# A change to a kernel

A Trainium2 kernel in raw Bass. Each change is traced through the code before it is run; then its result is given, and at the end why.

## The inputs

From the reference program:

~~~python
kernel_name = 'mk_gnn_resnorm_d4_gnn_r16_31a1ea'
~~~

The reference program's inputs, by name, type and shape:

~~~text
x: float32 [3125, 64]
src: int32 [103125]
dst: int32 [103125]
edge_attr_16: float32 [103125, 16]
edge_type_16: int32 [103125]
edge_type_4: int32 [103125]
edge_weight1: float32 [103125, 1]
L0_gnn_We: float32 [16, 64]
L0_gnn_be: float32 [64]
L0_gnn_W1: float32 [64, 64]
L0_gnn_b1: float32 [64]
L0_gnn_W2: float32 [64, 64]
L0_gnn_b2: float32 [64]
L1_gnn_We1: float32 [64, 128]
L1_gnn_as_e1: float32 [8, 16]
L1_gnn_ad_e1: float32 [8, 16]
L1_gnn_b_e1: float32 [128]
L1_gnn_bn1_g: float32 [128]
L1_gnn_bn1_b: float32 [128]
L1_gnn_We2: float32 [128, 256]
L1_gnn_as_e2: float32 [8, 32]
L1_gnn_ad_e2: float32 [8, 32]
L1_gnn_b_e2: float32 [32]
L1_gnn_Wd1: float32 [32, 128]
L1_gnn_as_d1: float32 [8, 16]
L1_gnn_ad_d1: float32 [8, 16]
L1_gnn_b_d1: float32 [128]
L1_gnn_bn2_g: float32 [128]
L1_gnn_bn2_b: float32 [128]
L1_gnn_Wd2: float32 [128, 512]
L1_gnn_as_d2: float32 [8, 64]
L1_gnn_ad_d2: float32 [8, 64]
L1_gnn_b_d2: float32 [64]
L2_gnn_W: float32 [4, 64, 64]
L2_gnn_b: float32 [4, 64]
L2_gnn_w_ih: float32 [192, 64]
L2_gnn_w_hh: float32 [192, 64]
L2_gnn_b_ih: float32 [192]
L2_gnn_b_hh: float32 [192]
L3_gnn_weight: float32 [16, 64, 64]
~~~

## The kernel

This version passes the check below. Parts that the changes do not touch are left out, as marked.

~~~python
from contextlib import ExitStack
import concourse.bass as bass
from concourse import mybir
ALU = mybir.AluOpType
ACT = mybir.ActivationFunctionType
AX = mybir.AxisListType.X
F32 = mybir.dt.float32
I32 = mybir.dt.int32
BF16 = mybir.dt.bfloat16
FP16 = mybir.dt.float16
N, E, D = 3125, 103125, 64
NB = 25
NP = NB * 128
ACW = NP + 128
NS = 31
NS2 = 26
HALF = 50
NT = 806
NTP = 812
NQ = (NT + 3) // 4
SP, SL = 116, 896
K = 13
KR = 2 * K + 2
NG = NT // K
BIG = 1.0e30
CHP = [(c, min(512, NP - c)) for c in range(0, NP, 512)]
CHUNKS = [(0, 4), (4, 4), (8, 4), (12, 1)]
NC_ = len(CHUNKS)
SW = 128 * NS
KG = 16
GR = [(c, min(KG, NT - c)) for c in range(0, NT, KG)]
NGR = len(GR)
# ... lines 33 to 38 stand in the diff
    def one(self):
        self.sent += self.step
        return self.sem, self.step
    def now(self):
        return self.sem, self.sent
    def next(self):
        self.taken += self.step
        return self.sem, self.taken
def build(nc, I, out):
    with ExitStack() as ctx:
        ctx.enter_context(nc.allow_non_contiguous_dma(reason="bias columns"))
        v, a, t, g, s = nc.vector, nc.scalar, nc.tensor, nc.gpsimd, nc.sync
        def sb(name, shape, dt=F32):
            return ctx.enter_context(nc.sbuf_tensor(name, shape, dt))
        def sig(name):
            return Sig(ctx.enter_context(nc.semaphore(name)))
        def dsig(name):
            return Sig(ctx.enter_context(nc.semaphore(name)), 16)
        def dram(name, shape, dt=F32):
            return nc.dram_tensor(name, shape, dt).ap()
        ps = [ctx.enter_context(nc.psum_tensor(f"ps{i}", [128, 512], F32)) for i in range(8)]
        V, A, T = sig("dve_done"), sig("act_done"), sig("pe_done")
        t2v, t2a, a2v = sig("pe_for_dve"), sig("pe_for_act"), sig("act_for_dve")
# ... lines 62 to 65 left out
        srcT = sb("srcT_s", [128, NT], I32)
        dstT = sb("dstT_s", [128, NT], I32)
        rel = sb("rel", [128, NT])
        ns = sb("ns", [SP, SL])
        dst0 = sb("dst0", [128, 7], I32)
        start = sb("start", [128, NB], I32)
        xn = sb("xn", [128, NB, D])
        pool = sb("pool", [128, NP + 1600 + 18716])
        xT = pool[:, 0:NP]
        wl = pool[:, NP:NP + 1600]
        arena = pool[:, NP + 1600:NP + 1600 + 18716]
        ACC = sb("ACC", [128, 5 * SPL])
        acc4 = ACC[:, 0:4 * ACW].rearrange("p (i n) -> p i n", i=4)
# ... lines 79 to 82 left out
        idx16 = acc4[:, 1, 1536:1536 + NT].bitcast(I32)
        ew = acc4[:, 1, 1536 + NT:1536 + 2 * NT]
# ... lines 85 to 88 left out
        endT = sb("endT", [128, NT])
        small = sb("small", [128, 240])
        onec = sb("onec", [128, 1])
        cfl = sb("cfl", [SP, 2])
        aux = sb("aux", [128, 2 * SP])
        frow = aux[0:8, :].rearrange("p (a q) -> p a q", a=2)
        tile_no = sb("tile_no", [128, 21], I32)
        tile_no, dst_before, tile_slot = (tile_no[:, 7 * j:7 * j + 7] for j in range(3))
        relS = small[:, 208:240]
        winS = aux[0:1, 100:132].bitcast(I32)
        rel2, pidx, win2 = pool[:, 21830:21830 + NS2], pool[:, 21860:21861], pool[0:1, 21870:21870 + NS2].bitcast(I32)
        need, tick = pool[0:1, 21900:21900 + NS2].bitcast(I32), pool[0:1, 21930:21990]
        first2, low = aux[:, 0:NB].bitcast(I32), aux[:, NB:2 * NB].bitcast(I32)
        tile_flag = aux[:, 50:64].rearrange("p (j k) -> p j k", k=2)
        ne = arena[0:SP, 9000:9000 + SL]
        dstS = arena[0:SP, 0:SL + 2].bitcast(I32)
        srcS = arena[0:SP, 4000:4000 + SL].bitcast(I32)
        brow = arena[0:1, 2000:2000 + NT]
        cb = arena[0:SP, 3000:3016]
        ws = arena[0:SP, 8000:8000 + SL]
        sf, sa_, sb_ = (arena[0:SP, 5000 + SL * j:5000 + SL * (j + 1)] for j in range(3))
# ... lines 110 to 113 left out
        key_d = dram("key_d", (SP, SL))
        flag_d = dram("flag_d", (4096, 2))
        cidx = arena[:, 17500:17500 + NT].bitcast(I32)
        keyT, cmul = (ACC[:, 3 * SPL + NT * j:3 * SPL + NT * (j + 1)] for j in range(2))
        cval = arena[:, 18306:18306 + 403].bitcast(FP16)
        et4 = arena[:, 11622:11622 + NT].bitcast(I32)
        ctmp = arena[:, 12428:12428 + NT].bitcast(I32)
        dlow = arena[:, 15750:15750 + SL].bitcast(I32)
        ctil = arena[:, 13234:13234 + NT].bitcast(I32)
        et4S = arena[0:SP, 14040:14040 + SL].bitcast(I32)
        zero = arena[:, 14950:15750].bitcast(FP16)
        types_in, key_out = dsig("types_in"), dsig("key_out")
        rows_in = [dsig("key_rows0_in"), dsig("key_rows1_in")]
        filled, flag0, flagged, counted = dsig("cnt_filled"), dsig("flag_zeroed"), dsig("flagged"), dsig("counted")
        late = [dsig("late_counts0"), dsig("late_counts1")]
        late_done = sig("late_chunks_done")
        counts_ready = sig("counts_ready")
        lists, srcs_in, next_in = dsig("lists_in"), dsig("srcS_in"), dsig("next_in")
        srcT_in = dsig("srcT_in")
        seg_d = dram("seg_d", (NGR, 128, 129))
        slot_d = dram("slot_d", (1, 4352))
        zeroed = dsig("edge_d_zeroed")
        mark = {}
# ... lines 137 to 146 left out
        HALVES = ((0, 403), (403, NT))
        def vector_scan(dst, src, back, init):
            v.wait_ge(*V.now())
            if back:
                v.tensor_tensor_scan(out=rv(dst), data0=rv(ne[:, :]), data1=rv(src), initial=init,
                                     op0=ALU.mult, op1=ALU.add).then_inc(*V.one())
            else:
                v.tensor_tensor_scan(out=dst, data0=ns[:, :], data1=src, initial=init,
                                     op0=ALU.mult, op1=ALU.add).then_inc(*V.one())
        def vector_carry(ends, back):
            er, cr = small[0:1, 0:SP], small[0:1, SP:2 * SP]
            res, cmp_ = small[0:SP, 232:233], small[0:SP, 236:237]
# ... lines 159 to 162 left out
            v.tensor_copy(er, ps[5][0:1, 0:SP]).then_inc(*V.one())
            v.memset(cr[:, SP - 1:SP] if back else cr[:, 0:1], 0.0).then_inc(*V.one())
            v.wait_ge(*V.now())
            if back:
                v.tensor_tensor_scan(out=rv(cr[:, 0:SP - 1]), data0=rv(frow[0:1, 1, 1:SP]), data1=rv(er[:, 1:SP]),
                                     initial=0.0, op0=ALU.mult, op1=ALU.add).then_inc(*V.one())
            else:
                v.tensor_tensor_scan(out=cr[:, 1:SP], data0=frow[0:1, 0, 0:SP - 1], data1=er[:, 0:SP - 1],
# ... lines 171 to 173 left out
            v.tensor_copy(res, ps[6][0:SP, 0:1]).then_inc(*V.one())
            return res
        def vector_prep():
            v.memset(ones[:, :], 1.0).then_inc(*V.one())
            v.memset(onec[:, :], 1.0).then_inc(*V.one())
            v.memset(ACC[:, 0:ACW], 0.0).then_inc(*V.one())
            v.memset(ACC[:, ACW:ACW + 8 * NTP], -BIG).then_inc(*V.one())
            v.memset(ACC[:, ACW + 8 * NTP:ACW + 8 * NTP + 64], 1.0).then_inc(*V.one())
# ... lines 182 to 200 left out
            for k in range(2):
                v.tensor_copy(cb[:, 8 * k:8 * k + 8], cfl[:, k:k + 1].to_broadcast([SP, 8])).then_inc(*V.one())
            mark["cb"] = V.now()
            v.wait_ge(*t2v.next())
            v.tensor_copy(frow[:, 0:2, :].rearrange("h a p -> h (a p)"), ps[2][0:8, 0:2 * SP]).then_inc(*V.one())
# ... lines 206 to 224 left out
            for c0, m in ((0, 4), (4, 3)):
                v.wait_ge(*t2v.next())
                v.tensor_copy(wv[:, c0:c0 + m, :],
                              ps[c0 // 4][:, 0:SP * m].rearrange("p (c q) -> p c q", q=SP)).then_inc(*V.one())
            v.wait_ge(next_in.sem, 16)
            v.tensor_tensor(out=endT[:, :], in0=dstT[:, :], in1=endT[:, :].bitcast(I32),
                            op=ALU.not_equal).then_inc(*V.one())
            v.tensor_copy(acc[0:D, 0:NP], xT[0:D, :]).then_inc(*V.one())
            v.wait_ge(*const.now())
        def vector_keys():
            v.wait_ge(types_in.sem, 32)
            v.tensor_scalar(dlow[0:SP, 0:SL], dstS[:, 1:SL + 1], 511, None, ALU.bitwise_and).then_inc(*V.one())
# ... lines 237 to 239 left out
            v.scalar_tensor_tensor(out=sf, in0=dlow[0:SP, 0:SL], scalar=12800.0, in1=sa_, op0=ALU.mult,
# ... lines 241 to 245 left out
            v.tensor_scalar(dlow[:, 0:NT], dstT[:, :], 511, None, ALU.bitwise_and).then_inc(*V.one())
            v.wait_ge(*V.now())
            v.scalar_tensor_tensor(out=keyT, in0=dlow[:, 0:NT], scalar=12800.0, in1=keyT, op0=ALU.mult,
# ... lines 249 to 273 left out
        def sync_keys():
            s.dma_start(et4, I["et4T"][:, :]).then_inc(*types_in.one())
            s.dma_start(et4S, I["et4S"][:, :]).then_inc(*types_in.one())
# ... lines 277 to 279 left out
            s.dma_start(flag_d.rearrange("(p j) o -> p (j o)", p=128), ACC[:, ACW + 8 * NTP:ACW + 8 * NTP + 64]).then_inc(*flag0.one())
        S0, count0 = ACW, ps[5][:, 0:128]
        key_rows = key_d.rearrange("p j -> (p j)")
        COUNTED = {"l0": (0, Q_A, (0, 2)), "a": (Q_A, Q_B - Q_A, (0, 2)), "b": (Q_B, NQ - Q_B, (0, 1, 2, 3)), "c": (0, Q_B, (1, 3))}
        count_rows = {
            "l0": [ACC[:, S0 + 3672 + 512 * j:S0 + 4184 + 512 * j] for j in range(2)],
            "a": [ACC[:, 17868 + 1024 * j:18892 + 1024 * j] for j in range(2)],
            "b": [ACC[:, 13804 + 2560 * j:16364 + 2560 * j] for j in range(2)],
            "c": [ACC[:, 13804 + 2560 * j:16364 + 2560 * j] for j in range(2)]}
        count_hits = {
            "l0": ACC[:, S0 + 4696:S0 + 5208], "a": pool[:, 20300:20812], "b": ACC[:, 18924:19948], "c": ACC[:, 18924:19948]}
        def quads_of(name, gi):
            q0, n, _ = COUNTED[name]
            return range(q0 + n * gi // NGR, q0 + n * (gi + 1) // NGR)
        def vector_tile_counts(name, q, row, which, unit):
            hits = count_hits[name].bitcast(FP16).rearrange("p (j c) -> p j c", c=512)
            v.wait_ge(*V.now())
            for j, k in enumerate(which):
                c = 4 * q + k
                if c < NT:
# ... lines 300 to 303 left out
        def vector_counts_done(name):
            q0, n, which = COUNTED[name]
            c0, c1, by = 4 * q0 + which[0], min(4 * (q0 + n), NT), which[1] - which[0]
# ... lines 307 to 329 left out
        dseg = [ACC[:, S0 + 520 * j:S0 + 520 * (j + 1)].rearrange("p (g c) -> p g c", c=130).bitcast(I32)
                for j in range(2)]
        fseg = [ACC[:, S0 + 1040 + 516 * j:S0 + 1040 + 516 * (j + 1)].rearrange("p (g c) -> p g c", c=129)
                for j in range(2)]
        dseg_in, fseg_out = [dsig("dseg0_in"), dsig("dseg1_in")], [dsig("fseg0_out"), dsig("fseg1_out")]
# ... lines 335 to 345 left out
        def sync_segments(j):
            if j < NSG:
# ... lines 348 to 350 left out
                s.dma_start(dseg[j % 2][:, 0:n, :],
                            I["dstR"][SG * j:SG * j + n].rearrange("g p c -> p g c")).then_inc(*dseg_in[j % 2].one())
# ... lines 353 to 358 left out
        def tensor_prep():
# ... lines 360 to 365 left out
            for k in range(2):
                mm = t.transpose(ps[2][0:8, SP * k:SP * (k + 1)], cb[:, 8 * k:8 * k + 8], ident[0:SP, 0:SP])
            mm.then_inc(*t2v.one())
            cmp_, cr = small[0:SP, 236:237], small[0:1, SP:2 * SP]
            for back in (False, True):
                t.wait_ge(*mark["ends", back])
                t.transpose(ps[5][0:1, 0:SP], cmp_, ident[0:SP, 0:SP]).then_inc(*t2v.one())
                t.wait_ge(*mark["carried", back])
                t.transpose(ps[6][0:SP, 0:1], cr, ident[0:1, 0:1]).then_inc(*t2v.one())
            t.wait_ge(*mark["ws"])
            for c0, m in ((0, 4), (4, 3)):
                for c in range(c0, c0 + m):
                    mm = t.transpose(ps[c0 // 4][:, SP * (c - c0):SP * (c - c0) + SP],
                                     ws[:, 128 * c:128 * c + 128], ident[0:SP, 0:SP])
                mm.then_inc(*t2v.one())
        def gpsimd_prep():
# ... lines 382 to 387 left out
            g.iota(ctil, [[1, NT]], base=0, channel_multiplier=0).then_inc(*const.one())
            g.iota(tile_no, [[128, 7]], base=0, channel_multiplier=1).then_inc(*const.one())
        def sync_prep():
            s.dma_start(srcT[:, :], I["srcT"][:, :]).then_inc(*srcT_in.one())
            s.dma_start(dstT[:, :], I["dstT"][:, :]).then_inc(*lists.one())
            s.dma_start(cst[:, :], I["cst"][:, :]).then_inc(*lists.one())
            s.dma_start(dst0[:, :], I["dst0"][:, :]).then_inc(*lists.one())
            s.dma_start(dst_before, I["dstL"][:, :]).then_inc(*lists.one())
            s.dma_start(dstS, I["dstS"][:, :]).then_inc(*lists.one())
            s.dma_start(xn[:, :, :], I["x"].rearrange("(b p) f -> p b f", p=128)).then_inc(*lists.one())
            s.dma_start(xT[0:D, :], I["xT"][:, :]).then_inc(*lists.one())
            s.dma_start(srcS, I["srcS"][:, :]).then_inc(*srcs_in.one())
            s.dma_start(endT[:, :].bitcast(I32), I["dstN"][:, :]).then_inc(*next_in.one())
            s.wait_ge(*mark["zeros"])
            s.dma_start(edge_d.rearrange("(p j) h -> p (j h)", p=128),
                        ACC[:, ACW:ACW + 8 * NTP]).then_inc(*zeroed.one())
# ... lines 404 to 409 left out
        def vector_windows(gi):
            s0 = gi * K // 4 * 4
            n = min(16, NT - s0)
            _, vals = nc.values_load_multi_w_load_instructions(
                dstT[0:1, s0:s0 + n], engines=[mybir.EngineType.DVE], min_val=0, max_val=N,
                skip_runtime_bounds_check_because="dstT is clamped to 0..N when it is loaded")
            return vals[gi * K - s0:gi * K - s0 + K]
        def vector_add_windows(gi, FA, o, added, banks):
            regs = vector_windows(gi)
            for c, (k0, m) in enumerate(CHUNKS):
                bk = (NC_ * gi + c) % banks
                v.wait_ge(o["mm"].sem, NC_ * gi + c + 1)
                for i in range(m):
                    win = acc[0:FA, bass.ds(regs[k0 + i], 128)]
# ... lines 424 to 429 left out
        def gpsimd_tile_flags():
            g.wait_ge(*flag0.now())
            g.wait_ge(*mark["tile_flags"])
            for j in range(7):
                g.indirect_dma_start(
                    out=flag_d, out_offset=bass.IndirectOffsetOnAxis(ap=tile_slot[:, j:j + 1], axis=0),
                    in_=tile_flag[:, j, :], in_offset=None).then_inc(*flagged.one())
        def gpsimd_gather(table, idx, gb, arrived, read, parts, free=0, ready=None, tiles=lambda gi: K):
            nb = len(gb)
            for gi in range(NG):
                b = gi % nb
                if ready is not None and gi == free:
                    g.wait_ge(*ready)
                    gpsimd_tile_flags()
                for k in range(tiles(gi)):
                    c = gi * K + k
                    part = [i for i, (k0, m) in enumerate(parts) if k0 == k]
                    if part and gi >= nb:
                        g.wait_ge(read.sem, len(parts) * (gi - nb) + part[0] + 1)
                    g.indirect_dma_start(
                        out=gb[b][:, k, :], out_offset=None, in_=table,
                        in_offset=bass.IndirectOffsetOnAxis(ap=idx[:, c:c + 1], axis=0)).then_inc(*arrived[b].one())
        def vector_onehot(gi, oh, o, count):
            b = gi % 2
            if gi >= 2:
                v.wait_ge(o["mm"].sem, NC_ * (gi - 1))
            v.tensor_tensor(out=oh[b], in0=count.unsqueeze(1).to_broadcast([128, K, 128]),
                            in1=rel[:, gi * K:(gi + 1) * K].unsqueeze(2).to_broadcast([128, K, 128]),
                            op=ALU.is_equal).then_inc(*o["oh"].one())
        def tensor_products(gi, msg, oh, FA, o, added, banks):
            b = gi % 2
            for c, (k0, m) in enumerate(CHUNKS):
                u = NC_ * gi + c
# ... lines 463 to 468 left out
        def pass_buffers(F, n):
            gb = [x.rearrange("p (k f) -> p k f", f=F) for x in (
                *(ACC[:, 16000 + K * F * j:16000 + K * F * (j + 1)] for j in range(n)),
                arena[:, 0:K * F], arena[:, K * F:2 * K * F])]
            o0 = 2 * K * F
            oh = [arena[:, o0 + j * K * 128:o0 + (j + 1) * K * 128].rearrange("p (k f) -> p k f", f=128)
                  for j in range(2)]
            return gb, oh
        def pass_signals(name, gb):
            return ({"mm": sig(f"mm_{name}"), "oh": sig(f"oh_{name}"), "msg": sig(f"msg_{name}")},
                    sig(f"added_{name}"), [dsig(f"gathered{j}_{name}") for j in range(len(gb))])
# ... lines 480 to 505 left out
        def vector_to_T():
            for j, b0 in enumerate(range(0, NB, 4)):
                nb = min(4, NB - b0)
                v.wait_ge(*t2v.next())
                v.tensor_copy(xT[0:D, 128 * b0:128 * (b0 + nb)], ps[j % 4][0:D, 0:128 * nb]).then_inc(*V.one())
                mark["toT", j] = V.now()
        def tensor_to_T():
            t.wait_ge(*mark["normed"])
            for j, b0 in enumerate(range(0, NB, 4)):
                nb = min(4, NB - b0)
                if j >= 4:
                    t.wait_ge(*mark["toT", j - 4])
                for b in range(b0, b0 + nb):
                    mm = t.transpose(ps[j % 4][0:D, 128 * (b - b0):128 * (b - b0) + 128], xn[:, b, :], ident[:, :])
                mm.then_inc(*t2v.one())
        def vector_add_transposed():
            for j, b0 in enumerate(range(0, NB, 8)):
                nb = min(8, NB - b0)
                v.wait_ge(*t2v.next())
                v.tensor_tensor(out=xn[:, b0:b0 + nb, :], in0=xn[:, b0:b0 + nb, :],
                                in1=ps[j % 4][:, 0:D * nb].rearrange("p (b f) -> p b f", f=D),
                                op=ALU.add).then_inc(*V.one())
        def tensor_add_transposed(src):
            for j, b0 in enumerate(range(0, NB, 8)):
                nb = min(8, NB - b0)
                for b in range(b0, b0 + nb):
                    mm = t.transpose(ps[j % 4][:, D * (b - b0):D * (b - b0) + D], src[0:D, 128 * b:128 * b + 128],
# ... lines 533 to 543 left out
        w0 = dsig("w0_in")
        ea_in = [dsig("ea0_in"), dsig("ea1_in")]
        eam = sig("l0_before_relu")
        o_m = 2 * K * 64 + 2 * K * 128
        mb = [arena[:, o_m + j * K * 65:o_m + (j + 1) * K * 65].rearrange("p (k f) -> p k f", f=65) for j in range(2)]
        o_e = o_m + 2 * K * 65
        ea = [arena[:, o_e + j * 256:o_e + (j + 1) * 256] for j in range(2)]
        deg, cum, one64 = acc[64:65, 0:NP], xT[64:65, :], onec[64:65, 0:1]
# ... lines 552 to 558 left out
        hotT.append(ACC[:, S0 + 5208:S0 + 6808].bitcast(FP16).rearrange("p (b e) -> p b e", e=128))
        nodes = ACC[:, S0 + 2072:S0 + 3672].bitcast(FP16).rearrange("p (b e) -> p b e", e=128)
# ... lines 561 to 566 left out
        def gathered_tiles(gi):
            return K - PG if gi >= FIRST else K
        def arrivals_l0(gi):
            return 16 * sum(gathered_tiles(x) for x in range(gi % GB0, gi + 1, GB0))
        def by_products(u):
            return FIRST <= u < NG
# ... lines 573 to 602 left out
        def vector_node_rows(u):
            v.wait_ge(rows_mm.sem, PG * (u - FIRST + 1))
            v.tensor_reduce(out=gb0[u % GB0][:, K - PG:K, :], in_=ps[3][:, 0:384].rearrange("p (t k f) -> p t f k", t=2, k=3),
                            axis=AX, op=ALU.add).then_inc(*rows_made.one())
        def tensor_src_rows(u):
# ... lines 608 to 611 left out
            for j in range(PG):
                c = u * K + K - PG + j
# ... lines 614 to 626 left out
        def vector_l0():
# ... lines 628 to 637 left out
            for gi in range(NG):
                vector_onehot(gi, oh0, o_l0, count0)
                vector_counts_l0(gi)
                if gi == NG - 1:
# ... lines 642 to 651 left out
        def scalar_l0():
            a.wait_ge(*mark["l0_ready"])
            for gi in range(NG):
                if gi >= 2:
                    a.wait_ge(o_l0["mm"].sem, NC_ * (gi - 1))
# ... lines 657 to 661 left out
        def tensor_l0():
            t.wait_ge(*w0.now())
            for gi in range(NG):
# ... lines 665 to 683 left out
        def sync_w0():
            s.dma_start(We7, I["L0_We7"][:, :]).then_inc(*w0.one())
            s.dma_start(W1, I["L0_gnn_W1"][:, :]).then_inc(*w0.one())
            s.dma_start(W2, I["L0_gnn_W2"][:, :]).then_inc(*w0.one())
            s.dma_start(b1, I["L0_gnn_b1"].unsqueeze(1)).then_inc(*w0.one())
            s.dma_start(b2, I["L0_gnn_b2"].partition_broadcast(128)).then_inc(*w0.one())
        def sync_l0():
            s.wait_ge(*mark["l0_ready"])
            s.wait_ge(*zeroed.now())
            for gi in range(NG):
# ... lines 694 to 696 left out
                s.dma_start(ea[b], I["ea7"][gi]).then_inc(*ea_in[b].one())
# ... lines 698 to 700 left out
        def gpsimd_l0():
            g.wait_ge(*srcT_in.now())
            gpsimd_gather(I["x"], srcT, gb0, arrived_l0, eam, PARTS, EARLY_GB, mark["l0_ready"],
# ... lines 704 to 711 left out
        gat_w = dsig("gat_w")
# ... lines 713 to 717 left out
        def vector_l0_end():
            v.wait_ge(*added_l0.now())
            v.tensor_tensor_scan(out=cum, data0=one64.to_broadcast([1, NP]), data1=deg, initial=0.0, op0=ALU.mult,
# ... lines 721 to 734 left out
            for j, b0 in enumerate(range(0, NB, 8)):
                nb = min(8, NB - b0)
                v.wait_ge(*t2v.next())
                v.tensor_tensor(out=xn[:, b0:b0 + nb, :], in0=xn[:, b0:b0 + nb, :],
                                in1=ps[2 + j % 2][:, 0:D * nb].rearrange("p (b f) -> p b f", f=D),
# ... lines 740 to 746 left out
        def tensor_l0_end():
# ... lines 748 to 757 left out
            for j, b0 in enumerate(range(0, NB, 8)):
                nb = min(8, NB - b0)
                if j >= 2:
                    t.wait_ge(*mark["mlp", j - 2])
                for b in range(b0, b0 + nb):
# ... lines 763 to 769 left out
        LATE_0, CHUNKS_D = NT // 2 - LATE_D, LATE_D // CHUNK + 1
        assert LATE_D % CHUNK == CHUNK - 1
        def scatter_counts(c0, c1, done=None):
            for i in range(c0, c1):
                c = 2 * i if i < NT // 2 else 2 * i - NT + 1
                if i == NT // 2:
                    g.wait_ge(*counted.now())
                if i in (0, 2 * Q_A, 2 * Q_B, NT // 2):
                    g.wait_ge(counts_ready.sem, (0, 2 * Q_A, 2 * Q_B, NT // 2).index(i) + 1)
                g.indirect_dma_start(
                    out=cnt_d, out_offset=bass.IndirectOffsetOnAxis(ap=cidx[:, c:c + 1], axis=0),
                    in_=cval[:, c:c + 1], in_offset=None).then_inc(*(done or counted).one())
        def gpsimd_late_counts(s0):
            g.wait_ge(*counted.now())
            g.memset(tick[:, 0:1], 0.0).then_inc(*late_done.one())
            for k in range(CHUNKS_D):
                scatter_counts(s0 + CHUNK * k, min(s0 + CHUNK * (k + 1), NT), late[k % 2])
# ... lines 787 to 800 left out
        sync_weights(64, 16, I[L + "We1"], I[L + "as_e1"], I[L + "ad_e1"])
# ... lines 802 to 805 left out
        lists_g = [dsig("gat_lists0"), dsig("gat_lists1")]
        gat_d, gat_sc, gat_b = (dsig(f"gat_{x}") for x in ("dd", "sc", "bias"))
        ini_in, ini_out, ini_back = dsig("gat_ini_in"), dsig("gat_ini_out"), dsig("gat_ini_back")
        tab = dsig("gat_table")
        gat_g = [dsig(f"gat_rows{j}") for j in range(3)]
        bn_in = dsig("bn_in")
        flag_in, slot_out = dsig("flag_in"), dsig("slot_out")
        scale_mm, scaled, turned, turn_out = sig("gat_scale_mm"), sig("gat_scaled"), sig("gat_turned"), sig("gat_turn_out")
        slot_hot, slot_mm, slot_add = sig("gat_slot_hot"), sig("gat_slot_mm"), sig("gat_slot_add")
        A5 = ACC[:, :].rearrange("p (i n) -> p i n", i=5)
# ... lines 816 to 818 left out
        flags, grs, nrow = pool[0:1, 15200:15200 + SPL], ACC[0:1, 13804:13804 + SPL], ACC[0:1, 2 * SPL:3 * SPL]
# ... lines 820 to 823 left out
        neg_in, rel_in = dsig("neg_in"), dsig("rel_in")
        quad_dst, quad_no = pool[:, 13100:13100 + NT].bitcast(I32), pool[:, 13910:13910 + NQ].bitcast(I32)
        quad_s, passed = pool[:, 14320:14320 + NQ], pool[:, 14730:14730 + NQ]
        upto, upto0 = pool[:, 15140:15140 + NS2], pool[:, 15170:15170 + NS2]
        quad_in, quad_nos = dsig("quad_first_in"), sig("quad_numbers")
        part_in, share_out = dsig("slot_parts_in"), dsig("shares_out")
# ... lines 830 to 833 left out
        def sync_slot_rows(gi):
            if gi == 0:
                sync_slot_flags(0)
                s.dma_start(quad_dst, I["dstT"][0, :].partition_broadcast(128)).then_inc(*quad_in.one())
# ... lines 838 to 926 left out
        def gat(name, kin, C, dst, following, bn):
# ... lines 928 to 938 left out
            ht = dram(name + "_h", (NP, RW))
            dtb = dram(name + "_d", (NP, 8))
# ... lines 941 to 950 left out
            layer = "abcd".index(name)
            p0, p1 = EARLY + GAP * layer, NT - GAP_D
# ... lines 953 to 965 left out
            nodes = ACC[:, 8128:9728].bitcast(FP16).rearrange("p (b e) -> p b e", e=128)
            x3 = ACC[:, 9728:9728 + 1200 * HV].bitcast(BF16).rearrange("p (b h k f) -> p b h k f", h=HV, k=3, f=32)
            o_s, o_h = (13804, 15200) if name == "a" else (10930, 13000)
            src16, ident16 = ACC[:, o_s:o_s + 403].bitcast(FP16), ACC[:, o_s + 410:o_s + 474].bitcast(FP16)
            mid, picks = ACC[:, o_s + 474:o_s + 475], ACC[0:96, o_s + 480:o_s + 480 + 128 * HV]
# ... lines 971 to 982 left out
            def gathered_of(gi):
                return 16 * sum(GR[x][1] - by_products(x) for x in range(gi % 3, gi + 1, 3))
# ... lines 985 to 1056 left out
            def scalar_pick(u, j):
                a.wait_ge(picked_mm.sem, pm0 + product_no(u, j) + 1)
                a.activation(picks, pick_out, ACT.Copy).then_inc(*picked.one())
# ... lines 1060 to 1064 left out
            def scalar_row_put(u, j):
                a.wait_ge(row_mm_.sem, rm0 + product_no(u, j) + 1)
                a.activation(gbr[:, product_tile(u, j) % RT, 0:RW], row_out, ACT.Copy).then_inc(*rows_put.one())
# ... lines 1068 to 1081 left out
            def vector_table():
# ... lines 1083 to 1102 left out
                v.memset(ACC[:, 0:NPL * SPL], 0.0).then_inc(*V.one())
# ... lines 1104 to 1115 left out
            def scalar_table():
                for i, (b0, n) in enumerate(chunks):
                    if i % 2 == 0:
                        a.wait_ge(*t2a.next())
                        a.activation(hb[:, b0:b0 + n, 8:RW],
                                     ps[BK[i % 7]][:, 0:n * HC].rearrange("p (b f) -> p b f", f=HC),
                                     ACT.Copy).then_inc(*A.one())
# ... lines 1123 to 1144 left out
            def gpsimd_table():
# ... lines 1146 to 1148 left out
                for b in range(NB):
                    if b == 8:
                        g.wait_ge(gat_d.sem, d0_ + 16)
                        for j in range(7):
                            g.indirect_dma_start(out=ini[:, j, :], out_offset=None, in_=dtb,
                                                 in_offset=bass.IndirectOffsetOnAxis(ap=dst0[:, j:j + 1], axis=0)
                                                 ).then_inc(*ini_in.one())
                    rows = min(128, N + 1 - 128 * b)
                    g.indirect_dma_start(
                        out=edge_d, out_offset=bass.IndirectOffsetOnAxis(ap=start[0:rows, b:b + 1], axis=0),
                        in_=sdn[0:rows, b, :], in_offset=None).then_inc(*gat_sc.one())
            RT = 32 if C == 64 else 48
# ... lines 1161 to 1221 left out
            def vector_edge_weights(gi):
                b, (c, n) = gi % 2, GR[gi]
                rows = gbr[:, c % RT:c % RT + n, :]
# ... lines 1225 to 1228 left out
                v.tensor_tensor(out=rows[:, :, mxc:mxc + 8],
# ... lines 1230 to 1232 left out
                v.tensor_copy(rows[:, :, 0:8], wk)
                for c1, m in halves(gi):
                    j = c1 - c
                    for q in range(j, j + m, PIECE):
                        n_ = min(PIECE, j + m - q)
                        gv = rows[:, q:q + n_, 8:RW].rearrange("p k (h c) -> p k h c", h=8)
# ... lines 1239 to 1281 left out
            def scalar_slots(tile, reg):
                last = tile % S == S - 1 or tile == NT - 1
# ... lines 1284 to 1291 left out
                if C == 64:
                    a.activation(win[:, 0:4, bass.ds(reg, 128)], pl[0].rearrange("p (i c) -> p i c", c=128),
                                 ACT.Copy)
                    a.activation(win[:, 4, bass.ds(reg, 128)], pl[1], ACT.Copy).then_inc(*(tile_out if last else A).one())
                else:
                    a.activation(win[:, 0:NPL, bass.ds(reg, 128)], pl[0].rearrange("p (i c) -> p i c", c=128),
                                 ACT.Copy).then_inc(*(tile_out if last else A).one())
            def scalar_pass():
                a.wait_ge(*mark["sums_zero"])
                scalar_exp(0)
                for gi in range(NGR):
                    c, n = GR[gi]
                    _, regs = nc.values_load_multi_w_load_instructions(
                        dstT[0:1, c:c + n], engines=[mybir.EngineType.Activation], min_val=0, max_val=N,
                        skip_runtime_bounds_check_because="dstT is clamped to 0..N when it is loaded")
                    for k in range(n):
                        scalar_slots(c + k, regs[k])
# ... lines 1309 to 1328 left out
            def tensor_tile(tile):
# ... lines 1330 to 1338 left out
                if tile % S == S - 1 or tile == NT - 1:
# ... lines 1340 to 1360 left out
            def gpsimd_pass():
# ... lines 1362 to 1366 left out
                for gi in range(NGR):
                    c0, n = GR[gi]
                    for c in range(c0, c0 + n - by_products(gi)):
                        if c >= RT and c % S == 0:
                            g.wait_ge(tile_mm.sem, tm0 + set_of(c - RT))
                        g.indirect_dma_start(
                            out=gbr[:, c % RT, 0:RW], out_offset=None, in_=ht,
                            in_offset=bass.IndirectOffsetOnAxis(ap=srcT[:, c:c + 1], axis=0)).then_inc(*gat_g[gi % 3].one())
                        if layer == 3:
                            scatter_counts(p0 + (p1 - p0) * c // NT, p0 + (p1 - p0) * (c + 1) // NT)
# ... lines 1377 to 1393 left out
            def sync_pass():
# ... lines 1395 to 1399 left out
                for gi in range(0, NGR, 2):
                    b, q, m, c = gi // 2 % 2, gi % 4, min(2, NGR - gi), GR[gi][0]
                    n = sum(GR[gi + i][1] for i in range(m))
# ... lines 1403 to 1550 left out
            def vector_slot_add(b):
                if b % 16 == 0:
                    n = min(16, NS - b)
                    _, held["regs"] = nc.values_load_multi_w_load_instructions(
                        winS[0:1, b:b + n], engines=[mybir.EngineType.DVE], min_val=0, max_val=NP,
                        skip_runtime_bounds_check_because="node numbers of slots, counted up from 0")
# ... lines 1557 to 1559 left out
                win = nsum[0:nout, bass.ds(held["regs"][b % 16], 128)]
                v.tensor_tensor(out=win, in0=win, in1=ps[5 + b % 2][0:nout, 0:128], op=ALU.add).then_inc(*slot_add.one())
            def scalar_merge():
                for b in range(NS):
# ... lines 1564 to 1566 left out
                    a.activation(ybuf[b % 2][:, 0:nout], ps[3 + b % 2][:, 0:nout], ACT.Copy).then_inc(*turn_out.one())
# ... lines 1568 to 1600 left out
            def vector_mean():
                if dst is not None:
                    v.wait_ge(gat_b.sem, b0_ + 16)
                    v.wait_ge(*slot_add.now())
                    v.tensor_scalar(dst[0][0:C, 0:NP], nsum[0:C, 0:NP], 0.125, small[0:C, 0:1], ALU.mult,
# ... lines 1606 to 1618 left out
        def batchnorm():
# ... lines 1620 to 1623 left out
            def vector_bn():
# ... lines 1625 to 1649 left out
                v.memset(xT[:, N:NP], 0.0).then_inc(*V.one())
                mark["bn_scale"] = V.now()
            def scalar_bn():
# ... lines 1653 to 1655 left out
                a.activation(o, x, ACT.Relu, bias=p[:, 2:3], scale=p[:, 5:6]).then_inc(*A.one())
# ... lines 1657 to 1659 left out
        w2, w3_in = dsig("w2_in"), dsig("w3_in")
# ... lines 1661 to 1669 left out
        def sync_l2_weights():
            s.wait_ge(*mark["wnn"])
            s.dma_start(wc[0:D, :], I["L2_W"][:, :]).then_inc(*w2.one())
            s.dma_start(wc[D:D + 1, :], I["L2_gnn_b"].rearrange("t e -> (t e)").unsqueeze(0)).then_inc(*w2.one())
            for p0, x in ((0, "L2_wih"), (D, "L2_whh")):
                s.dma_start(wzr[p0:p0 + D, 0:D], I[x][:, D:2 * D]).then_inc(*w2.one())
                s.dma_start(wzr[p0:p0 + D, D:2 * D], I[x][:, 0:D]).then_inc(*w2.one())
                s.dma_start(wnn[p0:p0 + D, p0:p0 + D], I[x][:, 2 * D:3 * D]).then_inc(*w2.one())
                s.dma_start(bih[p0:p0 + D, :], I["L2_bih"][:, :]).then_inc(*w2.one())
                s.dma_start(bhh[p0:p0 + D, :], I["L2_bhh"][:, :]).then_inc(*w2.one())
            for p0 in (0, D):
                s.dma_start(w3[p0:p0 + D, :], I["L3_W"][:, :]).then_inc(*w3_in.one())
        gat("a", 64, 16, None, (128, 32, I[L + "We2"], I[L + "as_e2"], I[L + "ad_e2"]),
            (I[L + "b_e1"], I[L + "bn1_g"], I[L + "bn1_b"]))
        batchnorm()
        gat("b", 128, 32, (xT, I[L + "b_e2"]), (32, 16, I[L + "Wd1"], I[L + "as_d1"], I[L + "ad_d1"]), None)
        gat("c", 32, 16, None, (128, 64, I[L + "Wd2"], I[L + "as_d2"], I[L + "ad_d2"]),
            (I[L + "b_d1"], I[L + "bn2_g"], I[L + "bn2_b"]))
        batchnorm()
        gat("d", 128, 64, (xT, I[L + "b_d2"]), None, None)
# ... lines 1690 to 1695 left out
        idx_in = dsig("idx_in")
        for dst_, src_ in ((ew, "ewT"), (idx16, "et16T")):
            s.dma_start(dst_, I[src_][:, :]).then_inc(*idx_in.one())
        both = acc4[:, 0, :]
        r_, z_, n_ = (gates[:, 512 * j:512 * (j + 1)] for j in range(3))
        GATES = [(256 * i, 256) for i in range(11)] + [(2816, NP - 2816)]
# ... lines 1702 to 1706 left out
        ring = [x.bitcast(FP16).rearrange("p (j c) -> p j c", c=128) for x in (
            arena[:, 10550:13750], arena[:, 13750:16950], *(
                ACC[:, 2 * ACW + 3200 * j:2 * ACW + 3200 * (j + 1)] for j in range(4)))]
        NR = len(ring)
        cnt_in = [dsig(f"cnt{j}_in") for j in range(NR)]
# ... lines 1712 to 1719 left out
        tb4 = [dsig(f"table_out{j}") for j in range(4)]
# ... lines 1721 to 1724 left out
        def vector_block(b, width, per, base):
            hb, j = block_buffers(width), b % 4
            for i, c in enumerate(range(0, width, 512)):
                if (b + i) % 2:
                    v.wait_ge(*t2v.next())
                    if b >= 4:
                        v.wait_ge(tb4[j].sem, base[j] + 16 * (b // 4))
# ... lines 1732 to 1734 left out
        def scalar_block(b, width, per, base):
            hb, j = block_buffers(width), b % 4
            for i, c in enumerate(range(0, width, 512)):
                if not (b + i) % 2:
                    a.wait_ge(*t2a.next())
                    if b >= 4:
                        a.wait_ge(tb4[j].sem, base[j] + 16 * (b // 4))
                    w = min(512, width - c)
                    a.activation(hb[j][:, c:c + w], ps[bank_of(b, i, per)][:, 0:w], ACT.Copy).then_inc(*A.one())
# ... lines 1744 to 1753 left out
        def sync_block(b, tb, width, per):
            for i in range(per):
                s.wait_ge(*mark["blk", b, i])
            s.dma_start(tb[128 * b:128 * b + 128, :], block_buffers(width)[b % 4]).then_inc(*tb4[b % 4].one())
# ... lines 1758 to 1790 left out
        def scalar_state(stp, i):
            c, w = GATES[i]
            a.wait_ge(*mark["h", stp, i])
            a.activation(both[D:2 * D, c:c + w], xT[0:D, c:c + w], ACT.Copy).then_inc(*state.one())
# ... lines 1795 to 1802 left out
        def table_stage(tb, width, per):
            base = [x.sent for x in tb4]
            for b in range(NB):
                vector_block(b, width, per, base)
            for b in range(NB):
                scalar_block(b, width, per, base)
            for b in range(0, NB, 2):
                tensor_blocks(b)
            for b in range(NB):
                sync_block(b, tb, width, per)
        def vector_step_pass(o, added, oh):
            v.wait_ge(*V.now())
            for x in tb4:
                v.wait_ge(*x.now())
            v.memset(acc[0:D, :], 0.0).then_inc(*V.one())
            count = ps[7][:, 0:128]
            v.tensor_copy(count, iota[:, :]).then_inc(*V.one())
            v.wait_ge(*V.now())
            mark["step_ready"] = V.now()
            for gi in range(NG):
                vector_onehot(gi, oh, o, count)
                if gi:
# ... lines 1825 to 1839 stand in the diff
                t.wait_ge(o["oh"].sem, gi + 1)
                t.wait_ge(o["msg"].sem, gi + 1)
                tensor_products(gi, gb[gi % len(gb)], oh, D, o, added, 6)
            t.wait_ge(*added.now())
        def edge_pass(name, tb, idx):
            gb, oh = pass_buffers(D, 2)
            o, added, arrived = pass_signals(name, gb)
            vector_step_pass(o, added, oh)
            scalar_step_pass(o, arrived, gb)
            tensor_step_pass(o, added, oh, gb)
# ... lines 1850 to 1856 stand in the diff
            n = NB * stp + b
            if n >= 2:
                t.wait_ge(row_rest.sem, n - 1)
            if stp and (b % 2 == 0 and b <= 22):
                t.wait_ge(*mark["h", stp - 1, b // 2])
            t.matmul(ps[6 + b % 2][:, 0:256], xT[0:D + 1, 128 * b:128 * b + 128], wc, start=True,
                     stop=True).then_inc(*row_mm.one())
        def scalar_row_high(r0, b):
            a.wait_ge(row_mm.sem, r0 + b + 1)
            a.activation(table[:, b, :, 0, :], ps[6 + b % 2][:, 0:256].rearrange("p (t f) -> p t f", f=D),
                         ACT.Copy).then_inc(*row_high.one())
        def vector_row_rest(r0, b):
            if r0 + b >= 2:
                v.wait_ge(row_low.sem, r0 + b - 1)
            v.wait_ge(row_high.sem, r0 + b + 1)
            v.tensor_tensor(out=rest[b % 2].rearrange("p (t f) -> p t f", f=D),
                            in0=ps[6 + b % 2][:, 0:256].rearrange("p (t f) -> p t f", f=D),
                            in1=table[:, b, :, 0, :], op=ALU.subtract).then_inc(*row_rest.one())
        def scalar_row_mid(r0, b):
            a.wait_ge(row_rest.sem, r0 + b + 1)
            a.activation(table[:, b, :, 1, :], rest[b % 2].rearrange("p (t f) -> p t f", f=D),
                         ACT.Copy).then_inc(*row_mid.one())
# ... lines 1879 to 1887 left out
        def sync_counts(stp):
# ... lines 1889 to 1891 left out
            for b, h in ORDER:
                u = half_of(stp, b, h)
                if stp == 0 and h == 0:
                    if b < NS2 - 1:
                        s.wait_ge(late_done.sem, s.value_load(need[0:1, b + 1:b + 2], min_val=1, max_val=CHUNKS_D + 1))
# ... lines 1897 to 1958 left out
        def vector_window(stp, b):
            if b % 16 == 0:
                n = min(16, NS2 - b)
                _, win_regs["now"] = nc.values_load_multi_w_load_instructions(
                    win2[0:1, b:b + n], engines=[mybir.EngineType.DVE], min_val=0, max_val=NP,
                    skip_runtime_bounds_check_because="node numbers of slots, counted up from 0")
# ... lines 1965 to 1967 left out
            w = acc[0:D, bass.ds(win_regs["now"][b % 16], 128)]
# ... lines 1969 to 2045 left out
        def scalar_step(stp):
            last, r0 = stp == 4, NB * stp
            if stp == 0:
                a.activation(both[D:2 * D, 0:NP], xT[0:D, :], ACT.Copy).then_inc(*state.one())
# ... lines 2050 to 2060 left out
            for i in range(NCOL - 2):
                scalar_gate_rz(stp, i)
                scalar_gate_n(stp, i)
                if not last:
                    scalar_state(stp, i)
            scalar_gate_rz(stp, NCOL - 2)
            if last:
                scalar_gate_n(stp, NCOL - 2)
                scalar_gate_rz(stp, NCOL - 1)
                scalar_gate_n(stp, NCOL - 1)
            else:
                scalar_rows(r0 + NB, 0, 1)
                scalar_row_high(r0 + NB, 1)
                scalar_gate_n(stp, NCOL - 2)
                scalar_row_mid(r0 + NB, 1)
                scalar_rows(r0 + NB, 2, 3)
                scalar_state(stp, NCOL - 2)
                scalar_rows(r0 + NB, 3, AHEAD)
        for stp in range(5):
            vector_step(stp)
        for stp in range(5):
            scalar_step(stp)
# ... lines 2083 to 2091 stand in the diff
        def columns_of(p0, j, odd):
            b = blocks_of(j, odd)
            x = xT[p0:p0 + D, 1024 * j:min(1024 * j + 1024, NP)].rearrange("p (b c) -> p b c", c=128)
            return x[:, odd::2, :] if len(b) > 1 else x[:, odd:odd + 1, :]
        def vector_even_T():
            for j in range(4):
                n = len(blocks_of(j, 0))
                v.wait_ge(*t2v.next())
                v.tensor_copy(columns_of(0, j, 0), ps[2 * (j % 2)][0:D, 0:128 * n].rearrange(
                    "p (b c) -> p b c", c=128)).then_inc(*V.one())
                mark["even", j] = V.now()
        def scalar_odd_T():
            for j in range(3):
                a.wait_ge(*t2a.next())
                a.activation(columns_of(D, j, 1), ps[2 * (j % 2) + 1][0:D, 0:512].rearrange("p (b c) -> p b c", c=128),
                             ACT.Copy).then_inc(*A.one())
                mark["odd", j] = A.now()
        def tensor_both_T():
            t.wait_ge(*mark["normed"])
            for j in range(4):
                for odd, what, out_ in ((0, "even", t2v), (1, "odd", t2a)):
                    if j >= 2 and blocks_of(j, odd):
                        t.wait_ge(*mark[what, j - 2])
# ... lines 2115 to 2123 left out
        tb = dram("t3", (NP, 1024))
        table_stage(tb, 1024, 2)
        barrier()
        edge_pass("l3", tb, idx16)
        v.tensor_scalar(acc[0:D, 0:NP], acc[0:D, 0:NP], 0.0, None, ALU.max).then_inc(*V.one())
# ... lines 2129 to 2134 left out
        stored = dsig("stored")
# ... lines 2136 to 2139 left out
def kernel(**inputs):
# ... lines 2141 to 2145 left out
    arr = {}
    def pad(v, n, fill=0):
        return np.concatenate([v, np.full((n - v.shape[0],) + v.shape[1:], fill, v.dtype)])
    def lay_t(v, fill=0):
        return pad(v, NT * 128, fill).reshape(NT, 128).T
    arr["srcT"] = lay_t(a["src"])
    dpad = np.concatenate([np.full(1, -1, a["dst"].dtype), pad(a["dst"], NGR * KG * 128 + 1, N)])
    rows = np.stack([dpad[t * 128:t * 128 + 130] for t in range(NGR * KG)])
    arr["dstR"] = np.repeat(rows.reshape(NGR, KG, 1, 130), 8, axis=2).reshape(NGR, 8 * KG, 130)
    nxt = rows[:NT, 2:].copy()
    nxt[:, 127] = -1
    arr["dstN"] = nxt.T
    arr["dstL"] = pad(dpad[0::128], 896, N)[:896].reshape(7, 128).T
    arr["dst0"] = pad(dpad[1::128], 896, N)[:896].reshape(7, 128).T
    cst = np.zeros((128, 1676), np.float32)
    for o, q, c, m, n in ((0, 1004, 16, 72, 128), (144, 1260, 32, 100, 32), (444, 1356, 64, 106, 64)):
        f = np.arange(8 * c)
        for r in (0, 32, 64):
            cst[r + f // c, o + 8 + f] = 1
        cst[(8 + f) % m, q + n * ((8 + f) // m) + f % n] = 1
    arr["cst"] = cst
    arr["dstT"] = lay_t(a["dst"], N)
# ... lines 2168 to 2173 stand in the diff
    arr["srcS"] = pad(a["src"], SP * SL).reshape(SP, SL)
    arr["x"] = pad(a["x"], NP)
    arr["xT"] = arr["x"].T
    ea = np.concatenate([pad(a["edge_attr_16"], NT * 128), np.ones((NT * 128, 1), np.float32)], axis=1)
    ea = ea.reshape(NG, K, 128, 17).transpose(0, 1, 3, 2)
    ea7, we7 = np.zeros((NG, 128, 256), np.float32), np.zeros((128, 448), np.float32)
    for j in range(7):
        ea7[:, 17 * j:17 * j + 17, 0:128] = ea[:, j]
        if j < 6:
            ea7[:, 17 * j:17 * j + 17, 128:256] = ea[:, 7 + j]
        we7[17 * j:17 * j + 16, 64 * j:64 * j + 64] = a["L0_gnn_We"]
        we7[17 * j + 16, 64 * j:64 * j + 64] = a["L0_gnn_be"]
    arr["ea7"], arr["L0_We7"] = ea7, we7
    for k, v in a.items():
        if k.startswith(("L0", "L1")) or k == "L2_gnn_b":
            arr[k] = v
    arr["L2_W"] = a["L2_gnn_W"].transpose(2, 0, 1).reshape(D, 4 * D)
    arr["L2_wih"] = a["L2_gnn_w_ih"].T
    arr["L2_whh"] = a["L2_gnn_w_hh"].T
    arr["L2_bih"] = a["L2_gnn_b_ih"].reshape(3, D).T
    arr["L2_bhh"] = a["L2_gnn_b_hh"].reshape(3, D).T
    arr["L3_W"] = a["L3_gnn_weight"].transpose(1, 0, 2).reshape(D, 16 * D)
    arr = {"i_" + k: np.ascontiguousarray(v) for k, v in arr.items()}
    aps = {k[2:]: nc.dram_tensor(k, v.shape, mybir.dt.from_np(v.dtype), kind="ExternalInput").ap()
           for k, v in arr.items()}
    out = nc.dram_tensor("o", (N, D), F32, kind="ExternalOutput").ap()
    build(nc, aps, out)
    r = run(nc, [arr], core_ids=[0])
    return r.results[0]["o"]
~~~

## The check

Each version is built for the chip and then run in the instruction-level simulator with its race detector on. The run must end, and the outputs must be finite and agree with the reference within bounds. A version can fail by a data race, a semaphore race, a deadlock, NaN or inf, wrong values, a read of memory that it has not written, or a refusal by the build. The simulator fills memory that was never written with NaN and refuses most reads of bytes that still belong to an earlier tile.

## Change 1, to the kernel above

~~~diff
--- before.py
+++ after.py
@@ -33,6 +33,8 @@
 SPL = 4064
 PG, FIRST = 2, 6
 Q_A, Q_B = 31, 82
+ROW_GROUPS = list(range(3, NG, 4))
+NROW = len(ROW_GROUPS)
 class Sig:
     def __init__(self, sem, step=1):
         self.sem, self.step, self.sent, self.taken = sem, step, 0, 0
@@ -1825,15 +1827,50 @@
                     vector_add_windows(gi - 1, D, o, added, 6)
             vector_add_windows(NG - 1, D, o, added, 6)
             v.wait_ge(*added.now())
+        row_src, row_idx = (ACC[0:1, 6656 + 128 * NROW * j:6656 + 128 * NROW * (j + 1)].bitcast(I32) for j in range(2))
+        row_tile = [ACC[:, 10496 + 64 * i:10560 + 64 * i] for i in range(NROW)]
+        row_lists, row_in = dsig("row_lists_in"), [dsig(f"row_tiles{j}_in") for j in range(3)]
+        def tiles_of(gi):
+            return K - 1 if gi in ROW_GROUPS else K
+        def sync_row_lists():
+            s.dma_start(row_src, I["srcR"][:, :]).then_inc(*row_lists.one())
+            s.dma_start(row_idx, I["et16R"][:, :]).then_inc(*row_lists.one())
+        def vector_row_lists():
+            v.wait_ge(*row_lists.now())
+            v.scalar_tensor_tensor(out=row_idx, in0=row_src, scalar=16.0, in1=row_idx, op0=ALU.mult,
+                                   op1=ALU.add).then_inc(*V.one())
+            mark["row_idx"] = V.now()
+        def sync_row_tiles(rows):
+            for x in tb4:
+                s.wait_ge(*x.now())
+            s.wait_ge(*mark["row_idx"])
+            for i in range(NROW):
+                if i >= 3:
+                    s.wait_ge(row_in[i % 3].sem, 16 * 128 * (i // 3))
+                for e0 in range(128 * i, 128 * i + 128, 16):
+                    _, regs = nc.values_load_multi_w_load_instructions(
+                        row_idx[0:1, e0:e0 + 16], engines=[mybir.EngineType.SP], min_val=0, max_val=16 * NP - 1,
+                        skip_runtime_bounds_check_because="sources are node numbers, types are 0 to 15")
+                    for e in range(16):
+                        p = e0 - 128 * i + e
+                        s.dma_start(row_tile[i][p:p + 1, :],
+                                    rows[bass.ds(regs[e], 1), :]).then_inc(*row_in[i % 3].one())
         def scalar_step_pass(o, arrived, gb):
             a.wait_ge(*mark["step_ready"])
             nb = len(gb)
             for gi in range(NG):
                 b = gi % nb
-                a.wait_ge(arrived[b].sem, 16 * K * (gi // nb + 1))
+                a.wait_ge(arrived[b].sem, 16 * sum(tiles_of(x) for x in range(b, gi + 1, nb)))
                 for k in range(K):
                     c = gi * K + k
-                    weigh = a.activation(gb[b][:, k, :], gb[b][:, k, :], ACT.Copy, scale=ew[:, c:c + 1])
+                    rows = gb[b][:, k, :]
+                    if k >= tiles_of(gi):
+                        i = ROW_GROUPS.index(gi)
+                        a.wait_ge(row_in[i % 3].sem, 16 * 128 * (i // 3 + 1))
+                        if gi >= nb:
+                            a.wait_ge(o["mm"].sem, NC_ * (gi - nb + 1))
+                        rows = row_tile[i]
+                    weigh = a.activation(gb[b][:, k, :], rows, ACT.Copy, scale=ew[:, c:c + 1])
                 weigh.then_inc(*o["msg"].one())
         def tensor_step_pass(o, added, oh, gb):
             for gi in range(NG):
@@ -1850,7 +1887,9 @@
             for x in tb4:
                 g.wait_ge(*x.now())
             g.wait_ge(*mark["step_ready"])
-            gpsimd_gather(tb.rearrange("n (t e) -> (n t) e", e=D), idx, gb, arrived, o["mm"], CHUNKS)
+            rows = tb.rearrange("n (t e) -> (n t) e", e=D)
+            sync_row_tiles(rows)
+            gpsimd_gather(rows, idx, gb, arrived, o["mm"], CHUNKS, tiles=tiles_of)
         row_mm, row_high, row_rest = sig("row_mm"), sig("row_high"), sig("row_rest")
         row_mid, row_low = sig("row_mid"), sig("row_low")
         def tensor_row(stp, b):
@@ -2083,9 +2122,11 @@
             tensor_step(stp)
             sync_counts(stp)
         barrier()
+        sync_row_lists()
         vector_add_transposed()
         tensor_add_transposed(xT)
         vector_layernorm()
+        vector_row_lists()
         scalar_layernorm()
         def blocks_of(j, odd):
             return range(8 * j + odd, min(8 * j + 8, NB), 2)
@@ -2168,6 +2209,8 @@
     arr["et4S"] = pad(a["edge_type_4"], SP * SL).reshape(SP, SL)
     arr["et4T"] = lay_t(a["edge_type_4"])
     arr["et16T"] = lay_t(a["edge_type_16"])
+    for name, x in (("srcR", "src"), ("et16R", "edge_type_16")):
+        arr[name] = pad(a[x], NT * 128).reshape(NT, 128)[[K * gi + K - 1 for gi in ROW_GROUPS]].reshape(1, 128 * NROW)
     arr["ewT"] = lay_t(a["edge_weight1"][:, 0])
     d = np.concatenate([np.full(1, -1, a["dst"].dtype), pad(a["dst"], SP * SL + 1, N)])
     arr["dstS"] = np.stack([d[p * SL:p * SL + SL + 2] for p in range(SP)])
~~~

### Trace

1. Hunks in order.
   - Constants: `ROW_GROUPS` and `NROW`.
   - Pass code: three ACC areas (`row_src`, `row_idx`, `row_tile`), one list semaphore, three `row_in` semaphores, `tiles_of`, the list load, the DVE index product, the SP row loads, and `scalar_step_pass` with a new arrival count and a new source for one tile.
   - `edge_pass`: calls `sync_row_tiles(rows)` and passes `tiles=tiles_of`.
   - Main line: `sync_row_lists()` after a barrier, and `vector_row_lists()` after the layernorm.
   - Host: `srcR` and `et16R`.

2. Constants. NG = 806/13 = 62, so `range(3, 62, 4)` gives 3, 7, ..., 59 and NROW = 15. `pass_buffers(D, 2)` gives two ACC buffers and two arena buffers, so nb = 4 and every row group has b = 3. Groups with b = 3 are exactly the row groups.

3. Host lists. The last tile of a row group is c = 13·gi + 12: 51 for gi = 3, 779 for gi = 59, below 806. `lay_t` puts edge 128c+p at `[p, c]`, and the new array puts the same edge at position p of row c. Both arrays have shape (1, 1920), matching the 1920-word slices. Names go through `"i_" + k` and `k[2:]`, so `I["srcR"]` and `I["et16R"]` exist.

4. ACC space. ACW = 3328. `row_src` is 6656..8576, `row_idx` 8576..10496, `row_tile` 10496..11456; ACC has 20320 columns. `ew` lies at 3328+1536+806 = 5670..6476, and `idx16` below it. The gather buffers are 16000..17664. The accumulator, which `vector_step_pass` clears, starts at 0 and fits below 3328. None overlap. The earlier ring buffers start at 2·ACW = 6656 and do cover the new areas, as do matmul reads of them.

5. Does the list load overwrite a ring still being read? `sync_row_lists()` follows `barrier()`, after the last step's code on every engine. The ring is read in the steps only. The barrier's body is left out, so its strength cannot be read. The place of `block_buffers(1024)` and any scratch of `vector_layernorm` are also left out; whether either shares 6656..11456 is not visible, and no verdict can be built on it.

6. Index product. `v.wait_ge(*row_lists.now())` is emitted after two sends, so it waits for 32, the full count of both DMAs. `scalar_tensor_tensor` computes src·16 + type, at most about 50015. The VectorE page of the Trainium skill makes integers exact in fp32 only below 2^24; this is far below. Both tensor inputs start on partition 0, so they share a quadrant, and output over `in1` is the same element order. Does the memory hold values? Both lists are loaded whole, 1920 words. This closes.

7. SP reads. `s.wait_ge(*mark["row_idx"])` uses the V value recorded after the product's increment. It is set at trace time, since `vector_row_lists()` is called before `edge_pass`. SP then loads 16 registers at a time: e0 = 0, 16, ..., 112 for i = 0; 896..1008 for i = 7; 1792..1904 for i = 14, ending at 1920. All are inside the list. `p = e0 - 128*i + e` runs 0..127, so every partition of each 64-column tile is written.

8. Table row. `tb` is (NP, 1024), rearranged to (51200, 64); row src·16+type is the same flattening that the gather uses. `max_val=16*NP - 1` = 51199 keeps the one-row slice inside. Are the table writes complete? SP waits on `x.now()` for all four `tb4`, the totals after `table_stage`. `now` counts every block store, so all stores have landed before the first row load. A completion wait is what the DMA page of the Trainium skill asks for, and it is present.

9. Semaphores of the rows. Each tile sends 128 DMAs at 16, so 2048. Tile 0, 3, 6, 9, 12 use `row_in[0]`; i = 3 waits for 2048, i = 12 waits for 8192, each before issuing. ACT waits `16 * 128 * (i // 3 + 1)`: 2048 for i = 0, 6144 for i = 7, 10240 for i = 14. Can DMAs of tile i+3 fill in for missing ones of tile i? SP issues i+3 only after the whole count of i has arrived. The partial-count hazard that the DMA page warns of is shut out by that line. Within one tile the wait asks for all 128, so mixed completions do no harm.

10. Gather counts. For b = 3 the ACT threshold is 16·12·n: 192 at gi = 3, 1536 at gi = 31 (n = 8), 2880 at gi = 59 (n = 15). The gather sends 12 per such group. For b = 0..2 the sum is 16·13·(gi//4 + 1), the old value; gi = 61 has b = 1 and 16 groups, 3328. Counts agree.

11. Reuse of gather buffer 3. Skipping k = 12 also skips the wait for part 3 in the gather. That wait guarded only slot 12, since k = 0, 4, 8 keep theirs. Who guards slot 12 now? ACT writes it after `a.wait_ge(o["mm"].sem, NC_ * (gi - nb + 1))`: at gi = 7 it is 16, all four chunks of group 3; at gi = 59 it is 224, all chunks of group 55. At gi = 3 no earlier group used the slot, and ACT already passed `step_ready`.

12. Can the gather of gi+4 increment `arrived[3]` before ACT's wait at gi? Its k = 0 waits for mm ≥ 4·gi + 1, which needs PE past `msg` ≥ gi+1, hence ACT past that wait. Ordered.

13. Deadlock. ACT at gi waits for mm of gi-4, whose `msg` was sent before. SP waits on DMA completions only, never on the pass. No cycle. SP is otherwise idle until the output.

14. ACT operands: in `row_tile[i]` [128, 64] and out `gb[b][:, k, :]` [128, 64], both SBUF fp32, scale a [128, 1] pointer. In row groups the last activation still carries `msg`, after the twelve before it on ScalarE's strict FIFO. Each row tile is written once, so no later write meets this read.

15. Registers and semaphore numbers: 120 loads of 16 registers on SP, and four more semaphores. The printed code already loads 16 at a time on other engines and reads SBUF into SP registers in `sync_counts`. The semaphore total cannot be formed from the printed lines.

16. Weighing. No fault appears in the printed lines. The riskiest new access is the row DMA into `row_tile` and its ACT read, closed by `a.wait_ge(row_in[i % 3].sem, 16 * 128 * (i // 3 + 1))` with SP's own wait. What remains is the unseen placement of other buffers and builder limits. The forecast is a pass.

Verdict before the run: it passes the check (chance of passing: 77 in 100).

### Result

The version passed the check.

## Why change 1 passed

A near version failed with a semaphore race:

~~~text
SemaphoreRace: SP (I-137101) increments semaphore 215:row_tiles0_in from 2048 to 2064 and is not ordered after Activation (I-133232)'s wait for it >= 2048, which can be met by SP (I-135293) (incremented it to 16), SP (I-135298) (incremented it to 32), SP (I-135303) (incremented it to 48), SP (I-135308) (incremented it to 64), SP (I-135313) (incremented it to 80), SP (I-135318) (incremented it to 96), SP (I-135323) (incremented it to 112), SP (I-135328) (incremented it to 128), SP (I-135333) (incremented it to 144), SP (I-135338) (incremented it to 160), SP (I-135343) (incremented it to 176), SP (I-135348) (incremented it to 192), SP (I-135353) (incremented it to 208), SP (I-135358) (incremen [cut]
~~~

From that version to this one:

~~~diff
--- before.py
+++ after.py
@@ -1830,5 +1830,5 @@
         row_src, row_idx = (ACC[0:1, 6656 + 128 * NROW * j:6656 + 128 * NROW * (j + 1)].bitcast(I32) for j in range(2))
         row_tile = [ACC[:, 10496 + 64 * i:10560 + 64 * i] for i in range(NROW)]
-        row_lists, row_in = dsig("row_lists_in"), [dsig("row_tiles0_in"), dsig("row_tiles1_in")]
+        row_lists, row_in = dsig("row_lists_in"), [dsig(f"row_tiles{j}_in") for j in range(3)]
         def tiles_of(gi):
             return K - 1 if gi in ROW_GROUPS else K
@@ -1846,4 +1846,6 @@
             s.wait_ge(*mark["row_idx"])
             for i in range(NROW):
+                if i >= 3:
+                    s.wait_ge(row_in[i % 3].sem, 16 * 128 * (i // 3))
                 for e0 in range(128 * i, 128 * i + 128, 16):
                     _, regs = nc.values_load_multi_w_load_instructions(
@@ -1853,5 +1855,5 @@
                         p = e0 - 128 * i + e
                         s.dma_start(row_tile[i][p:p + 1, :],
-                                    rows[bass.ds(regs[e], 1), :]).then_inc(*row_in[i % 2].one())
+                                    rows[bass.ds(regs[e], 1), :]).then_inc(*row_in[i % 3].one())
         def scalar_step_pass(o, arrived, gb):
             a.wait_ge(*mark["step_ready"])
@@ -1865,5 +1867,5 @@
                     if k >= tiles_of(gi):
                         i = ROW_GROUPS.index(gi)
-                        a.wait_ge(row_in[i % 2].sem, 16 * 128 * (i // 2 + 1))
+                        a.wait_ge(row_in[i % 3].sem, 16 * 128 * (i // 3 + 1))
                         if gi >= nb:
                             a.wait_ge(o["mm"].sem, NC_ * (gi - nb + 1))
~~~

The easiest place to break is the reuse of `row_in[i % 3]` by successive row tiles. Activation waits for a count of 2048 that must mean "all 128 row DMAs of tile 0", while SP runs ahead and could already be sending the next tile on the same semaphore.

The near version shows it. It had two semaphores and no SP wait, so tile 2 followed tile 0 on `row_tiles0_in`. SP's increment from 2048 to 2064 was "not ordered after Activation (I-133232)'s wait for it >= 2048", a wait that tile 0's increments are meant to meet. With both tiles in flight, any 128 completions could have made 2048.

The line that keeps it right is `s.wait_ge(row_in[i % 3].sem, 16 * 128 * (i // 3))` under `if i >= 3:`. Tile 3 is issued only after all of tile 0's 2048 has arrived; so only tile 0 can meet the wait for 2048. The DMA page states the rule: DMAs in flight on one semaphore let a later one's completions fill an earlier one's count. The third semaphore likely only lets SP run further ahead; two with the wait were not run.

On a chip the near version could have read rows not yet landed; not run.

The trace in hindsight. Step 9 decided it: it asked whether tile i+3 can fill in for tile i and closed that with SP's own wait. Its thresholds recount correctly: 2048, 6144, 8192, 10240.

Step 13 is false where it says "SP waits on DMA completions only": `s.wait_ge(*mark["row_idx"])` waits on DVE's V signal, as step 7 itself notes. No harm follows, because `vector_row_lists()` stands before the pass.

Steps 4 and 5 rest on left-out lines (the accumulator's definition, the barrier, the buffer layout), and step 13's "otherwise idle" is a guess. The result settles those doubts, and step 15's semaphore total, for the build and simulator.

To carry over. When a change spreads many DMAs over a few reused completion semaphores, check that the issuer waits for the earlier batch's full count, or for a signal sent after the consumer's wait for that count, before it sends the next batch on the same semaphore.
